# A change to a kernel

A Trainium2 kernel in Tile. Each change is traced through the code before it is run; then its result is given, and at the end why.

## The inputs

From the reference program:

~~~python
kernel_name = 'mk_gnn_preln_d1_gnn_r8_98e71b'
_drawn_inputs = setup_inputs
def setup_inputs(seed: int=0):
    np.random.seed(seed)
    _w = jnp.asarray
    def _rec_inputs():
        import jax
        import jax.numpy as jnp
        _gk = jax.random.key(seed)
        x = -0.0005121 + 1.001 * jax.random.normal(jax.random.fold_in(_gk, 1), (12500, 64), jnp.float32)
        _s = jax.random.randint(jax.random.fold_in(_gk, 2), (100000,), 0, 12500, jnp.int32)
        _d = jax.random.randint(jax.random.fold_in(_gk, 3), (100000,), 0, 12500, jnp.int32)
        _loop = jnp.arange(12500, dtype=jnp.int32)
        src = jnp.concatenate([_s, _d, _loop])
        dst = jnp.concatenate([_d, _s, _loop])
        _o = jnp.argsort(dst, stable=True)
        src = src[_o]
        dst = dst[_o]
        edge_weight1 = jax.random.uniform(jax.random.fold_in(_gk, 12), (212500, 1), jnp.float32, 0.0, 0.999999)
        return (x, src, dst, edge_weight1)
    x, src, dst, edge_weight1 = _rec_inputs()
    def _L0_gnn_setup():
        import jax, jax.numpy as jnp
        import numpy as np
        N_NODES = 6250
        N_EDGES = 100000
        NODE_NF = 64
        HIDDEN_NF = 128
        def _linear_params(key, fan_in, fan_out):
            kw, kb = jax.random.split(key)
            bound = 1.0 / np.sqrt(fan_in)
            W = jax.random.uniform(kw, (fan_in, fan_out), minval=-bound, maxval=bound, dtype=jnp.float32)
            b = jax.random.uniform(kb, (fan_out,), minval=-bound, maxval=bound, dtype=jnp.float32)
            return (W, b)
        key = jax.random.key(seed)
        ks = jax.random.split(key, 8)
        h = jax.random.normal(ks[0], (N_NODES, NODE_NF), dtype=jnp.float32)
        row = jax.random.randint(ks[1], (N_EDGES,), 0, N_NODES)
        col = jax.random.randint(ks[2], (N_EDGES,), 0, N_NODES)
        dist = jax.random.uniform(ks[3], (N_EDGES, 1), dtype=jnp.float32)
        eW1, eb1 = _linear_params(ks[4], 2 * NODE_NF + 1, HIDDEN_NF)
        eW2, eb2 = _linear_params(ks[5], HIDDEN_NF, HIDDEN_NF)
        nW1, nb1 = _linear_params(ks[6], HIDDEN_NF + NODE_NF, HIDDEN_NF)
        nW2, nb2 = _linear_params(ks[7], HIDDEN_NF, NODE_NF)
        return {'h': h, 'row': row, 'col': col, 'dist': dist, 'eW1': eW1, 'eb1': eb1, 'eW2': eW2, 'eb2': eb2, 'nW1': nW1, 'nb1': nb1, 'nW2': nW2, 'nb2': nb2}
    _L0_gnn_all = _L0_gnn_setup()
    _L0_gnn_in = {k: v for k, v in _L0_gnn_all.items() if k in ('eW1', 'eb1', 'eW2', 'eb2', 'nW1', 'nb1', 'nW2', 'nb2')}
    del _L0_gnn_all
    return {'x': x, 'src': src, 'dst': dst, 'edge_weight1': edge_weight1, 'L0_gnn_eW1': _L0_gnn_in['eW1'], 'L0_gnn_eb1': _L0_gnn_in['eb1'], 'L0_gnn_eW2': _L0_gnn_in['eW2'], 'L0_gnn_eb2': _L0_gnn_in['eb2'], 'L0_gnn_nW1': _L0_gnn_in['nW1'], 'L0_gnn_nb1': _L0_gnn_in['nb1'], 'L0_gnn_nW2': _L0_gnn_in['nW2'], 'L0_gnn_nb2': _L0_gnn_in['nb2']}
def setup_inputs(seed=0):
    import zlib
    import numpy as np
    out = dict(_drawn_inputs(seed))
    spreads = {}
    factors = {'edge_weight1': 43.543, 'L0_gnn_eb1': 2.706, 'L0_gnn_nb1': 4.602}
    for name, (base, spread) in spreads.items():
        noise = np.random.default_rng([zlib.crc32(name.encode()), seed]).standard_normal(out[name].shape)
        drawn = base * np.exp(spread * noise) if base else spread * noise
        out[name] = jnp.asarray(drawn.astype(out[name].dtype))
    for name, factor in factors.items():
        out[name] = (out[name] * factor).astype(out[name].dtype)
    return out
~~~

## The kernel

This version passes the check below. Parts that the changes do not touch are left out, as marked.

~~~python
import itertools
from contextlib import ExitStack
import concourse.bass as bass
import concourse.tile as tile
from concourse import mybir
from concourse._compat import with_exitstack
from concourse.masks import make_identity
F32 = mybir.dt.float32
F32R = mybir.dt.float32r
F16 = mybir.dt.float16
BF16 = mybir.dt.bfloat16
I32 = mybir.dt.int32
AF = mybir.ActivationFunctionType
OP = mybir.AluOpType
AX = mybir.AxisListType
PSUM = bass.MemoryType.PSUM
DRAM = bass.MemoryType.DRAM
P = 128
L = 125
WL = 60
STEP = 25
SPAN = 3 * STEP + WL
FEW = 12
HB = 64
BLK = 1024
HALF = BLK // 2
TB = BLK // P
PAIR = 2 * BLK
G = 4
# ... lines 30 to 33 left out
ENDS = [P * sum(n for n, _, _ in LEVELS[: w + 1]) for w in range(len(LEVELS))]
SURE = [end - spare for end, (_, _, spare) in zip(ENDS, LEVELS)]
ROWS = ENDS[-1]
# ... lines 37 to 41 left out
def rows_of(ap, parts):
    return bass.AP(tensor=ap.tensor, offset=ap.offset, ap=[[0, parts], [1, ap.shape[-1]]])
def halves(ap):
    return ap.bitcast(F32R)
@with_exitstack
def tile_gnn(ctx: ExitStack, tc: tile.TileContext, x, src, dst, ew, eW1, eb1, eW2, eb2, nW1, nb1, nW2, nb2, out):
    nc = tc.nc
    N, D = x.shape
    H = eW2.shape[0]
    E = src.shape[0]
    assert D == 64 and H == P and N % L == 0
    NB = N // L
    assert NB % G == 0 and NB <= P
    NP = -(-E // PAIR)
    LAST = E - (NP - 1) * PAIR
    PAD = PAIR - LAST
    assert LEVELS[-1][1] == -(-E // BLK) and PAD < BLK and PAD % FEW == 0 and (-PAD) % HALF >= FEW
    const = ctx.enter_context(tc.tile_pool(name="const", bufs=1))
    dram = ctx.enter_context(tc.tile_pool(name="dram", bufs=1, space=DRAM))
    q = dram.tile([(NB * CAP + 1) * P, W], F32, name="q")
    zeros = const.tile([ZP, P * G * W // ZP], F32, name="zeros")
    nc.gpsimd.memset(zeros, 0.0)
    quads = q[: NB * ROWS, :].rearrange("(b s) w -> b (s w)", s=G * ROWS)
    fills = [
        (w, B, r)
        for w, (_, _, spare) in enumerate(LEVELS)
        for r in range(SURE[w], ENDS[w], P)
        for B in range(0, NB // G, ZB)
    ]
    ready_at = {w: FILL0 + FILL_EACH * i + FILL_LATE for i, (w, _, _) in enumerate(fills)}
    filled = {w: [] for w in ready_at}
    def fill(w, B, r):
        part = quads[B : B + ZB, r * G * W : min(r + P, ENDS[w]) * G * W].rearrange("b (r n) -> r b n", r=ZP)
        i = nc.scalar.dma_start(part, zeros[:, None, : part.shape[-1]].to_broadcast(list(part.shape))).ins
        for group in ("rows", "loads"):
            tc.declare_no_dep(i, group=group, reason="rows of ranks that lie before the empty slots")
        tc.add_to_no_dep_group(f"fills{w}", i)
        filled[w].append(i.name)
    def rows16(dma, to, of):
        for part in (slice(0, 112), slice(112, L)):
            dma(to[part], of[part])
# ... lines 83 to 88 stand in the diff
    nc.vector.tensor_copy(identb, ident)
    part_i = const.tile([P, 1], I32, name="part_i")
    nc.gpsimd.iota(part_i, pattern=[[0, 1]], base=0, channel_multiplier=1)
    part = const.tile([P, 1], F32, name="part")
    nc.vector.tensor_copy(part, part_i)
    part1 = const.tile([P, 1], F32, name="part1")
    nc.vector.tensor_scalar(part1, part, 1.0, None, op0=OP.add)
    nodes_i = const.tile([P, L], I32, name="nodes_i")
    nc.gpsimd.iota(nodes_i, pattern=[[1, L]], base=1, channel_multiplier=0)
    nodes1 = const.tile([P, L], F32, name="nodes1")
    nc.vector.tensor_copy(nodes1, nodes_i)
    diff = const.tile([P, P], I32, name="diff")
    nc.gpsimd.iota(diff, pattern=[[1, P]], base=0, channel_multiplier=-1)
    w1 = const.tile([P, 2, H], F32, name="w1")
    w1n = const.tile([P, H], F32, name="w1n")
# ... lines 104 to 120 stand in the diff
    nc.vector.scalar_tensor_tensor(same, plus, -float(HB), part, op0=OP.mult, op1=OP.add)
    nc.vector.tensor_scalar(plus, same, float(WL + 2), None, op0=OP.is_equal)
    nc.vector.scalar_tensor_tensor(same, plus, -1e6, same, op0=OP.mult, op1=OP.add)
# ... lines 124 to 131 stand in the diff
    nc.vector.tensor_scalar(since, diff, 0.5, float(G), op0=OP.is_lt, op1=OP.mult)
    earlier = const.tile([P, TB, TB], BF16, name="earlier")
    nc.vector.memset(earlier, 0.0)
    for j in range(1, TB):
# ... lines 136 to 141 stand in the diff
    tb = dram.tile([P * NB, 2 * H], F32, name="tb")
    ews = dram.tile([2, NP, 2, 2, HALF], F32, name="ews")
    rowsD = const.tile([NP, 2, 2, HALF], BF16, name="rowsD")
    tb0 = dram.tile([P * NE, 2 * H], F32, name="tb0")
    ta_buckets, tb_buckets = (t.rearrange("(l b) f -> l b f", b=NB) for t in (ta, tb))
    def product(s, hr, ps, tag, to):
        abs_ = []
        for a in range(2):
            half = slice(a * D, (a + 1) * D)
            ab = ps.tile([P, G // 2, H], F32, name="ab", tag=tag)
            for i in range(G // 2):
                nc.tensor.matmul(ab[:, i], hr[half, i, :], w1[half, s, :], start=True, stop=True)
            abs_.append(ab)
        to = to.rearrange("l (i a) k h -> l a k i h", a=2)
        for a in range(2):
            nc.scalar.copy(halves(to[:, a, 0]), abs_[a])
# ... lines 158 to 211 stand in the diff
    wk = ctx.enter_context(tc.tile_pool(name="wk", bufs=2))
    cnt = ctx.enter_context(tc.tile_pool(name="cnt", bufs=1))
    qsp = ctx.enter_context(tc.tile_pool(name="qs", bufs=8))
    top = ctx.enter_context(tc.tile_pool(name="to", bufs=6))
    with ExitStack() as work:
        mm = work.enter_context(tc.tile_pool(name="mm", bufs=4, space=PSUM))
        p2p = work.enter_context(tc.tile_pool(name="p2", bufs=2, space=PSUM))
        sgp = work.enter_context(tc.tile_pool(name="sg", bufs=1, space=PSUM))
        work.enter_context(
            tc.manual_schedule(
                engines={mybir.EngineType.PE, mybir.EngineType.DVE, mybir.EngineType.Activation, mybir.EngineType.SP}
            )
        )
        misc = sgp.tile([P, 2 * NB + L], F32, name="misc")
        upto, numbers, spots = misc[:, :NB], misc[:, NB : 2 * NB], misc[:, 2 * NB :]
        nc.tensor.matmul(upto, before, none, start=True, stop=True)
        nc.vector.tensor_scalar(numbers, nodes1[:, :NB], -1.0, None, op0=OP.add)
        nc.vector.tensor_copy(spots, nodes1)
        zone = const.tile([P, NB], F32, name="zone")
        nc.vector.tensor_scalar(zone, nodes1[:, :NB], -(0.5 + G / 2), 1.0 / G, op0=OP.add, op1=OP.mult)
        nc.vector.tensor_scalar(zone, zone, float(3 * 2**22), None, op0=OP.add)
        nc.vector.tensor_scalar(zone, zone, -float(3 * 2**22), None, op0=OP.add)
        nc.vector.scalar_tensor_tensor(zone, zone, float(ROWS * G - G), numbers, op0=OP.mult, op1=OP.add)
        nc.vector.tensor_copy(upto, zone)
        blk, lists, ranked, summed = {}, {}, {}, {}
        nblocks = -(-E // BLK)
        needed = [min(w for w, (_, end, _) in enumerate(LEVELS) if s < end) for s in range(nblocks)]
        def load_rows(s):
            if s < nblocks:
                p, g = s // 2, s % 2
                if g == 0:
                    for a in range(2):
                        at = a * HB + WL
                        nc.sync.dma_start(extras[p % 2][at : at + 2], ews[:, p, :, a])
        def spread(s):
            if s < nblocks:
                p, g = s // 2, s % 2
                bc = mm.tile([P, HALF], F32, name="bc", tag="mm")
                for a in range(2):
                    of = identb[:NP, p : p + 1].to_broadcast([NP, HB])
                    nc.tensor.matmul(bc[a * HB : (a + 1) * HB], of, rowsD[:, a, g], start=True, stop=True)
                lists[s] = bc
        def load(s):
            if s < nblocks:
                p, g = s // 2, s % 2
                win = wins[p % NW]
                table, end = (tb0, NE * P) if s < EARLY else (tb, NB * P)
                assert s < EARLY or len(done_b) == NB // G
                if g == 0:
                    at = nc.sync.value_load(base_i[:, p : p + 1], min_val=0, max_val=end - SPAN)
                    for a in range(2):
                        rows = table[bass.ds(at, SPAN), :]
                        of = [[2 * H, WL], [4 * STEP * H, 2], [1, 2 * H]]
                        of = bass.AP(tensor=rows.tensor, offset=rows.offset + 2 * a * STEP * H, ap=of)
                        nc.sync.dma_start(win[a * HB : a * HB + WL, :, a].rearrange("p g k h -> p g (k h)"), of)
                blk[s] = [win[:, g], ld.tile([P, HALF], F32, name="pick")]
            load_rows(s + 1)
        def count(s):
            if s >= nblocks:
                return
            win, pick = blk[s]
# ... lines 273 to 313 left out
            to = top.tile([P, TB], I32, name="to")
# ... lines 315 to 319 left out
        def counted(s):
# ... lines 321 to 327 left out
            for limit, op in limits:
                u = wk.tile([1, NB + 1], F32, name="u")
                nc.vector.tensor_tensor(u[:, :NB], upto[:1], zone[:1], op=OP.subtract)
                nc.vector.tensor_scalar(u[:, :NB], u[:, :NB], float(G * limit), None, op0=op)
                nc.vector.tensor_reduce(u[:, NB:], u[:, :NB], AX.X, OP.max)
                nc.vector.tensor_tensor(bad[:1, 1:2], bad[:1, 1:2], u[:, NB:], op=OP.add)
            if closed and LEVELS[needed[s]][2]:
                nc.vector.scalar_tensor_tensor(upto, zone, float(G * ENDS[needed[s]]), upto, op0=OP.add, op1=OP.max)
        def send(s):
            p, g = s // 2, s % 2
            win, pick = blk.pop(s)
            n = min(BLK, E - s * BLK)
            nt = -(-n // P)
            two = [2 if G + t < nt else 1 for t in range(min(G, nt))]
            to = ranked.pop(s)
            places = locE[:, g * TB : (g + 1) * TB, p].rearrange("p (a i t) -> p i t a", a=2, i=2)
            for i in range(2):
                mine = [(t, k) for t, k in enumerate(two) if t // 2 == i]
                qp = mm.tile([P, 2, 2, H], F32, name="qp", tag="mm")
                for t, k in mine:
                    for v in range(2):
                        nc.tensor.matmul(
                            qp[:, t % 2, :k],
                            halves(pick[:, t * P : (t + 1) * P]),
                            halves(win[:, :k, v]),
# ... lines 353 to 356 left out
                same = [(slice(0, 2), 2)] if mine == [(2 * i, 2), (2 * i + 1, 2)] else [
                    (slice(t % 2, t % 2 + 1), k) for t, k in mine
                ]
                for ts, k in same:
                    nc.scalar.copy(qs[:, ts, :k, :H], qp[:, ts, :k, :])
                for ts, k in same:
                    at = places[:, i, ts, :k]
                    nc.scalar.copy(qs[:, ts, :k, H:], at[:, :, :, None].to_broadcast(list(at.shape) + [W - H]))
                for a in range(2):
                    for t in range(2 * i, 2 * i + 2):
# ... lines 367 to 370 left out
                        ins = nc.gpsimd.indirect_dma_start(
                            out=q[:],
                            out_offset=bass.IndirectOffsetOnAxis(ap=to[:k, j : j + 1], axis=0),
                            in_=qs[:k, t % 2, a, :],
                            in_offset=None,
                        ).ins
                        tc.declare_no_dep(ins, group="rows", reason="each edge has a row of its own")
                        tc.declare_no_dep(ins, group="loads", reason="loaded ranks were full before")
                        for w in filled:
                            if s < ready_at[w]:
                                tc.declare_no_dep(ins, group=f"fills{w}", reason="ranks before the empty slots")
                            for zeroed in filled[w] if s >= ready_at[w] else []:
                                tc.add_manual_dep(ins, zeroed, AFTER)
                        tc.add_to_no_dep_group("rows", ins)
                        tc.add_to_no_dep_group(f"rows{needed[s]}", ins)
# ... lines 386 to 391 stand in the diff
                i, rest = divmod(s - FILL0, FILL_EACH)
                if rest == 0 and 0 <= i < len(fills):
                    fill(*fills[i])
# ... lines 395 to 400 stand in the diff
                    pending[needed[s]] -= 1
                    yield
        batches = [(w, B, n) for w, (n, _, _) in enumerate(LEVELS) for B in range(NB // G)]
        steps = [(w, B, n, g) for w, B, n in batches for g in range(n)]
        PIECES = 1 + TB // G
        pending = [needed.count(w) for w in range(len(LEVELS))]
        batch, st = {}, {}
        most = max(n for _, _, n in batches)
        def fetch(i):
            if i >= len(batches):
                return
            c, B, n = batches[i]
            assert not any(pending[: c + 1])
            at = B * G * ROWS + G * (ENDS[c] - n * P)
            qt = ld2.tile([P, G * most, W], F32, name="qt")
            ins = nc.sync.dma_start(
                qt[:, : G * n, :].rearrange("p j w -> p (j w)"),
                q[at : at + G * n * P, :].rearrange("(p j) w -> p (j w)", p=P),
# ... lines 419 to 423 left out
            batch[c, B] = [qt, None, None]
            if c == len(LEVELS) - 1:
                node_in[B] = nodes_in(B, ndp[0])
        def fetch_a(i):
            if i >= len(batches):
                return
            c, B, n = batches[i]
            while B not in done_a:
                next(feed)
            a = lda.tile([P, G, 2 * H], F32, name="a")
            nc.sync.dma_start(a, ta_buckets[:, B * G : B * G + G])
            batch[c, B][1] = a
        def of(k):
            c, B, n, g = steps[k]
            return batch[c, B], [((g * G + t) % n * G + (g * G + t) // n, (g * G + t) // n) for t in range(G)]
        def s_turn(k):
            tops = st[k]["one"].rearrange("p g l -> p (g l)").bitcast(BF16)
            lr = mm.tile([L, G, P], F32, name="lr", tag="mm")
            for t in range(G):
                nc.tensor.matmul(lr[:, t, :], tops[:, 2 * t * L + 1 : 2 * (t + 1) * L : 2], identb, start=True, stop=True)
            st[k]["lr"] = lr
        def s_one_t(k):
            oneT = wk.tile([L, G, P], F32, name="oneT")
            nc.scalar.copy(halves(oneT), st[k].pop("lr"))
            st[k]["oneT"] = oneT
        def s_pt(k):
            (qt, a, _), tiles = of(k)
            oneT = st[k].pop("oneT")
            pt = mm.tile([P, G, P], F32, name="pt", tag="mm")
            for t, (j, _) in enumerate(tiles):
                nc.tensor.matmul(
                    pt[:, t, :], qt[:, j, :H], ident, is_transpose=True, start=t == 0, stop=False, skip_group_check=True
                )
            for b, same in itertools.groupby(range(G), lambda t: tiles[t][1]):
                same = list(same)
                cols = slice(same[0], same[-1] + 1)
# ... lines 460 to 471 left out
            c, B, n, g = steps[k]
# ... lines 473 to 475 left out
        def s_one(k):
            (qt, _, _), tiles = of(k)
            c, B, n, g = steps[k]
            wide = [P, G // n, n, L]
            loc = qt[:, : G * n, H : H + 1].rearrange("p (j b) w -> p b j w", b=G)
            one = ones_.tile([P, G, L], F32, name="one")
# ... lines 482 to 492 left out
        def s_p2(k):
            e1, p2 = st[k].pop("e1"), st[k].pop("p2")
            for t in range(G):
                nc.tensor.matmul(
                    p2[:, t, :], e1[:, t, :], w2, start=False, stop=t == G - 1, skip_group_check=True
                )
            e2 = wk.tile([P, G, H], F32, name="e2")
            nc.scalar.activation(e2, p2, AF.Silu)
            st[k]["e2"] = e2
        def s_seg(k):
            c, B, n, g = steps[k]
            item, tiles = of(k)
            if g == 0:
                item[2] = sgp.tile([P, G, L], F32, name="seg")
            e2, one = st[k].pop("e2"), st[k].pop("one")
            for t, (j, b) in enumerate(tiles):
                nc.tensor.matmul(item[2][:, b, :], e2[:, t, :], one[:, t, :], start=j < G, stop=j >= G * (n - 1))
        def s_add(k):
            c, B, n, g = steps[k]
            if g < n - 1:
                return
            v = aggT[:, B * G : B * G + G, :]
            seg = batch.pop((c, B))[2]
            if c == 0:
                nc.vector.tensor_copy(v, seg)
            else:
                nc.vector.tensor_tensor(v, v, seg, op=OP.add)
            if c == len(LEVELS) - 1:
                tails.append(nodes(B, *node_in.pop(B), mm, ndp[1], "mm"))
# ... lines 522 to 526 left out
        def norm(xs, n):
            xs = xs[:, :n, :]
            wide = [P, n, D]
            mean = fp.tile([P, NE], F32, name="mean")[:, :n]
            nc.vector.tensor_reduce(mean, xs, AX.X, OP.add)
            nc.vector.tensor_scalar(mean, mean, 1.0 / D, None, op0=OP.mult)
            cen = fp1.tile([P, NE, D], F32, name="cen")[:, :n]
            nc.vector.tensor_tensor(cen, xs, mean[:, :, None].to_broadcast(wide), op=OP.subtract)
            nc.scalar.activation(xs, cen, AF.Square)
            yield
            var = fp.tile([P, NE], F32, name="var")[:, :n]
            nc.vector.tensor_reduce(var, xs, AX.X, OP.add)
            nc.vector.tensor_scalar(var, var, 1.0 / D, EPS, op0=OP.mult, op1=OP.add)
            nc.scalar.activation(var, var, AF.Sqrt)
            yield
            nc.vector.reciprocal(var, var)
            nc.vector.scalar_tensor_tensor(xs, cen, 0.0, var[:, :, None].to_broadcast(wide), op0=OP.max, op1=OP.mult)
            yield
        def turned(xs, g):
            ht = mm.tile([P, G // 2, P], F32, name="ht", tag="mm")
            for i in range(G // 2):
                nc.tensor.transpose(
                    ht[:, i, :], xs[:, g + 2 * i : g + 2 * i + 2, :].rearrange("p j d -> p (j d)"), ident
                )
            hr = fp.tile([P, G // 2, P], F32, name="hr")
            nc.scalar.copy(hr, ht)
            return hr
        def first_rows(g):
            hr = turned(x0, g)
            yield
# ... lines 557 to 563 stand in the diff
        def loaded(b0, n, xs):
            for part_ in (slice(0, 112), slice(112, L)):
                nc.sync.dma_start(xs[part_, :n, :], x_rows[part_, b0 : b0 + n, :])
            yield
        def normed(b0, n, xs):
            yield from norm(xs, n)
            yield
            ready.add(b0)
        def products(b0, g, xs):
            assert b0 in ready
            b = b0 + g
            hr = turned(xs, g)
# ... lines 576 to 582 stand in the diff
            got = fp.tile([P, G, 2, H], F32, name="got", tag="rows")
            yield from product(1, hr, mm, "mm", got)
            yield
            nc.sync.dma_start(tb_buckets[:, b : b + G, :], got.rearrange("p g k h -> p g (k h)"))
            done_b.append(b // G)
            yield
        def turns(todo, width):
            todo, doing = [x if type(x) is tuple else (None, x) for x in todo], []
            while todo or doing:
                if todo and len(doing) < width and (todo[0][0] is None or todo[0][0] in ready):
                    doing.append(todo.pop(0)[1])
                for d in list(doing):
                    if next(d, 0) == 0:
                        doing.remove(d)
                    else:
                        yield
        def destinations():
            lim = lp.tile([NP, 1], F32, name="lim")
            nc.vector.tensor_scalar(lim, part[:NP], EARLY / 2 - 0.5, float((NB - NE) * P), op0=OP.is_gt, op1=OP.mult)
            nc.vector.tensor_scalar(lim, lim, float(NE * P - SPAN), None, op0=OP.add)
            nc.scalar.copy(f, dstR)
            yield
            nc.vector.tensor_scalar(lo[:, 0:1], fv[:, 0, 0:1], lim, None, op0=OP.min)
            lot = mm.tile([1, NP], F32, name="lot", tag="mm")
            nc.tensor.transpose(lot, lo[:, 0:1], ident[:NP, :NP])
            for h in range(1, 4):
                nc.vector.tensor_scalar(lo[:, h : h + 1], lo[:, 0:1], float(h * STEP), None, op0=OP.add)
            yield
            nc.scalar.copy(base_i, lot)
            for g in range(2):
                nc.vector.tensor_tensor(
                    rowsD[:, :, g, :],
                    fv[:, 2 * g : 2 * g + 2, :],
# ... lines 616 to 622 stand in the diff
            yield
# ... lines 624 to 629 stand in the diff
                for k0 in range(h * TB, (h + 1) * TB, 4):
                    tr = mm.tile([P, 4, NP], F32, name="tr", tag="mm")
                    for k in range(4):
                        nc.tensor.transpose(tr[:, k, :], v[:, (k0 + k) * P : (k0 + k + 1) * P], ident[:NP, :NP])
                    nc.scalar.add(to[:, k0 : k0 + 4, :], tr, 1.0 if to is locE else 0.0)
                    yield
        def edge_weights():
            nc.scalar.copy(halves(ewH), ewR)
            nc.gpsimd.tensor_tensor(ewR, ewR, ewH, op=OP.subtract)
            for i, v in enumerate((ewH, ewR)):
                nc.sync.dma_start(ews[i], v.rearrange("p (g a e) -> p g a e", g=2, a=2))
            yield
        def checks():
            ends = lp.tile([NP, 2, 4], F32, name="ends")
            for i, (op, sign, limit) in enumerate(((OP.max, 1.0, WL - 0.5), (OP.min, -1.0, 0.5))):
                nc.vector.tensor_reduce(ends[:, i, :], fv, AX.X, op)
                nc.vector.tensor_tensor(ends[:, i, :], ends[:, i, :], lo, op=OP.subtract)
                nc.vector.tensor_scalar(ends[:, i, :], ends[:, i, :], sign, limit, op0=OP.mult, op1=OP.is_gt)
                yield
            nc.vector.tensor_reduce(bad[:NP, 0:1], ends.rearrange("p i g -> p (i g)"), AX.X, OP.max)
            yield
        def groups():
            starts = list(range(0, NB, CH))
            size = lambda b0: min(CH, NB - b0)
            of = [(b0, size(b0), xss[i % len(xss)]) for i, b0 in enumerate(starts)]
            todo = [loaded(*of[0]), loaded(*of[1]), normed(*of[0])]
            for i, b0 in enumerate(starts):
                if i + 2 < len(starts):
                    todo.append((b0, loaded(*of[i + 2])))
                todo += [(b0, products(b0, g, of[i][2])) for g in range(0, size(b0), G)]
                if i + 1 < len(starts):
# ... lines 661 to 706 stand in the diff
                for _ in range(4):
                    next(feed, None)
        aggp = ctx.enter_context(tc.tile_pool(name="aggp", bufs=1))
        aggT = aggp.tile([P, NB, L], F32, name="aggT")
        b2f = aggp.tile([P, G, H], F32, name="b2f")
        eb2r = b2f[0:1, 0, :]
        for t in range(G):
            nc.sync.dma_start(b2f[0:1, t, :], rows_of(eb2, 1))
        for _ in range(2):
            p2 = p2p.tile([P, G, H], F32, name="p2")
            nc.tensor.matmul(p2, ones, b2f[0:1], start=True, stop=True)
            nc.scalar.copy(b2f, p2)
        ld2 = work.enter_context(tc.tile_pool(name="ld2", bufs=NQ))
        lda = work.enter_context(tc.tile_pool(name="lda", bufs=NA))
        ones_ = work.enter_context(tc.tile_pool(name="ones", bufs=NO))
# ... lines 722 to 726 left out
        for done in range(1, goal_of(0) + 1):
            next(pieces)
            for _ in range(3):
# ... lines 730 to 740 left out
        at = 0
        for k in range(first, len(steps) + 2):
            for s in turn:
                if s is None:
                    while len(marks) > 1 and at >= marks[1][0]:
                        marks.pop(0)
                    if len(marks) > 1:
                        (t0, n0), (t1, n1) = marks[:2]
                        goal = n0 + (n1 - n0) * (at + 1 - t0) / (t1 - t0)
# ... lines 750 to 752 left out
                    at += 1
                    for _ in range(2):
                        if not ndp and next(feed, 0) == 0:
                            feeding.close()
                            for name, bufs in (("nd_in", NQ + 2), ("nd", 2)):
                                ndp.append(work.enter_context(tc.tile_pool(name=name, bufs=bufs, side="right")))
                    if tails and next(tails[0], 0) == 0:
                        tails.pop(0)
                else:
                    f, ahead = s
                    if 0 <= k + ahead < len(steps):
                        f(k + ahead)
# ... lines 765 to 779 stand in the diff
        with tc.tile_pool(name="fin", bufs=2) as fin, tc.tile_pool(name="fps", bufs=4, space=PSUM) as fps:
            for B in range(NB // G):
                for _ in nodes(B, *nodes_in(B, fin), fps, fin, "fps"):
                    pass
def general_sums(tc, N, E, NB, H, src, dst, ew, ta, tb, aggT, w1d_row, eb1, w2, ident, ones, eb2r, part):
    nc = tc.nc
    NR = -(-(N + P) // P)
    ET = E // P
    with ExitStack() as ctx:
        gd = ctx.enter_context(tc.tile_pool(name="gd", bufs=1, space=DRAM))
        gc = ctx.enter_context(tc.tile_pool(name="gc", bufs=1))
        gw = ctx.enter_context(tc.tile_pool(name="gw", bufs=1))
        gp = ctx.enter_context(tc.tile_pool(name="gp", bufs=1, space=PSUM))
        sums = gd.tile([NR * P, H], F32, name="sums")
        w1d = gc.tile([P, H], F32, name="w1d")
        nc.sync.dma_start(w1d, rows_of(w1d_row, P))
        eb1b = gc.tile([P, H], F32, name="eb1b")
        nc.sync.dma_start(eb1b, rows_of(eb1, P))
# ... lines 798 to 802 left out
        diff = gc.tile([P, P], I32, name="diff")
        nc.gpsimd.iota(diff, pattern=[[1, P]], base=0, channel_multiplier=-1)
        before = gc.tile([P, P], F32, name="before")
        nc.vector.tensor_scalar(before, diff, 0.0, None, op0=OP.is_lt)
        spare = gc.tile([P, 1], F32, name="spare")
        nc.vector.tensor_scalar(spare, part, float(N), None, op0=OP.add)
        def tile_of(at, n):
            col = lambda v: v[bass.ds(at, n)].rearrange("(p o) -> p o", o=1)
            si = gw.tile([P, 1], I32, name="si")
            nc.sync.dma_start(si[:n], col(src))
            di = gw.tile([P, 1], I32, name="di")
            nc.sync.dma_start(di[:n], col(dst))
            w = gw.tile([P, 1], F32, name="w")
            nc.sync.dma_start(w[:n], ew[bass.ds(at, n), :])
            pre = gw.tile([P, H], F32, name="gpre")
            nc.vector.tensor_scalar(pre[:n], w1d[:n], w[:n], None, op0=OP.mult)
            nc.vector.tensor_tensor(pre[:n], pre[:n], eb1b[:n], op=OP.add)
            for k, (idx, table) in enumerate(((si, ta[:]), (di, tb[:]))):
                got = gw.tile([P, 2 * H], F32, name=f"got{k}")
                nc.gpsimd.indirect_dma_start(
# ... lines 823 to 825 left out
                    in_offset=bass.IndirectOffsetOnAxis(ap=idx[:n, :], axis=0),
                )
                nc.vector.tensor_tensor(got[:n, :H], got[:n, :H], got[:n, H:], op=OP.add)
                nc.vector.tensor_tensor(pre[:n], pre[:n], got[:n, :H], op=OP.add)
            sf = gw.tile([P, 1], F32, name="gsf")
            nc.vector.tensor_copy(sf[:n], si[:n])
            srow = gp.tile([P, P], F32, name="srow")
            nc.tensor.transpose(srow[:n, :n], sf[:n].to_broadcast([n, n]), ident[:n, :n])
            same = gw.tile([P, P], F32, name="same")
            nc.vector.tensor_tensor(same[:n, :n], srow[:n, :n], sf[:n].to_broadcast([n, n]), op=OP.is_equal)
# ... lines 836 to 839 left out
            to = gw.tile([P, 1], F32, name="gto")
# ... lines 841 to 853 left out
            ps = gp.tile([P, H], F32, name="gps")
            nc.tensor.matmul(ps[:n], same[:n, :n], e2[:n], start=True, stop=True)
            add = gw.tile([P, H], F32, name="gadd")
# ... lines 857 to 868 left out
        for b in range(NB):
            sb = gw.tile([L, H], F32, name="sb")
# ... lines 871 to 898 left out
~~~

## The check

Each version is built for the chip and then run in the instruction-level simulator with its race detector on. The run must end, and the outputs must be finite and agree with the reference within bounds. A version can fail by a data race, a semaphore race, a deadlock, NaN or inf, wrong values, a read of memory that it has not written, or a refusal by the build. The simulator fills memory that was never written with NaN and refuses most reads of bytes that still belong to an earlier tile. Tile gives a tile its slot at its first write; tiles of one tag take their slots in the order in which the code first writes them, while other ready work may be reordered; a deadlock over slots is found when the kernel is built.

## Change 1, to the kernel above

~~~diff
--- before.py
+++ after.py
@@ -83,6 +83,36 @@
     CH = 12
     NE, EARLY = 16, 30
     x_rows = x.rearrange("(l b) d -> l b d", b=NB)
+    feeding, listing = ExitStack(), ExitStack()
+    fp = feeding.enter_context(tc.tile_pool(name="fp", bufs=3, side="right"))
+    fp1 = feeding.enter_context(tc.tile_pool(name="fp1", bufs=1, side="right"))
+    lp = listing.enter_context(tc.tile_pool(name="lists", bufs=1, side="right"))
+    xss = [fp1.tile([P, CH, D], F32, name=f"xs{i}") for i in range(3)]
+    x0 = lp.tile([P, NE, D], F32, name="x0")
+    srcR = lp.tile([NP, PAIR], I32, name="srcR")
+    dstR = lp.tile([NP, PAIR], I32, name="dstR")
+    f, sf, t = (lp.tile([NP, PAIR], F32, name=n) for n in ("f", "sf", "t"))
+    fv = f.rearrange("p (g e) -> p g e", e=HALF)
+    lo = lp.tile([NP, 4], F32, name="lo")
+    ewR, ewH = (lp.tile([NP, PAIR], F32, name=n) for n in ("ewR", "ewH"))
+    nc.vector.memset(srcR[96:NP, LAST:], N)
+    nc.vector.memset(ewR[96:NP, LAST:], 0.0)
+    ones = const.tile([1, P], F32, name="ones")
+    nc.vector.memset(ones, 1.0)
+    warm = const.tile([1, 1], F32, name="warm")
+    nc.scalar.activation(warm, ones[:, 0:1], AF.Sqrt)
+    nc.sync.dma_start(x0, x[: NE * P, :].rearrange("(p j) d -> p j d", j=NE))
+    vec = lambda v, lo_, n, m: bass.AP(tensor=v.tensor, offset=v.offset + lo_, ap=[[m, n], [1, m]])
+    for to, v in ((srcR, src), (dstR, dst), (ewR, ew)):
+        for p0, p1 in ((0, 96), (96, NP - 1)):
+            nc.sync.dma_start(to[p0:p1, :], vec(v, p0 * PAIR, p1 - p0, PAIR))
+        nc.sync.dma_start(to[NP - 1 : NP, :LAST], vec(v, (NP - 1) * PAIR, 1, LAST))
+    last = bass.AP(tensor=dst.tensor, offset=dst.offset + E - FEW, ap=[[PAD, 1], [0, PAD // FEW], [1, FEW]])
+    nc.scalar.dma_start(dstR[NP - 1 : NP, LAST:].rearrange("p (r e) -> p r e", e=FEW), last)
+    three = const.tile([3, H], F32, name="three")
+    three2 = const.tile([3, 2, H], F32, name="three2")
+    nc.scalar.dma_start(three[0:2, :], rows_of(eW1[2 * D : 2 * D + 1, :], 2))
+    nc.scalar.dma_start(three[2:3, :], rows_of(eb1, 1))
     ident = const.tile([P, P], F32, name="ident")
     make_identity(nc, ident)
     identb = const.tile([P, P], BF16, name="identb")
@@ -104,17 +134,6 @@
     for a in range(2):
         half = slice(a * D, (a + 1) * D)
         nc.gpsimd.dma_start(w1[half, :, :], eW1[: 2 * D, :].rearrange("(s k) f -> k s f", s=2))
-        nc.gpsimd.dma_start(w1n[half, :], nW1[:D, :])
-    w2 = const.tile([P, H], F32, name="w2")
-    nc.gpsimd.dma_start(w2, eW2)
-    w1g = const.tile([P, H], F32, name="w1g")
-    nc.gpsimd.dma_start(w1g, nW1[D:, :])
-    w2n = const.tile([P, D], F32, name="w2n")
-    nc.gpsimd.dma_start(w2n, nW2)
-    nb1c = const.tile([P, 1], F32, name="nb1c")
-    nc.gpsimd.dma_start(nb1c, bass.AP(tensor=nb1.tensor, offset=nb1.offset, ap=[[1, P], [1, 1]]))
-    nb2b = const.tile([P, D], F32, name="nb2b")
-    nc.gpsimd.dma_start(nb2b, rows_of(nb2, P))
     same = const.tile([P, 1], F32, name="same")
     plus = const.tile([P, 1], F32, name="plus")
     nc.vector.tensor_scalar(plus, part, HB - 0.5, None, op0=OP.is_gt)
@@ -124,8 +143,6 @@
     extras = [const.tile([P, 2, HALF], F32, name=f"extra{i}") for i in range(2)]
     for extra in extras:
         nc.vector.tensor_copy(extra, plus[:, :, None].to_broadcast([P, 2, HALF]))
-    ones = const.tile([1, P], F32, name="ones")
-    nc.vector.memset(ones, 1.0)
     before = const.tile([P, P], BF16, name="before")
     nc.vector.tensor_scalar(before, diff, 0.5, float(G), op0=OP.is_gt, op1=OP.mult)
     since = const.tile([P, P], BF16, name="since")
@@ -136,6 +153,7 @@
         nc.vector.memset(earlier[:, j, :j], float(G))
     none = const.tile([P, NB], BF16, name="none")
     nc.vector.memset(none, 0.0)
+    flag_i = const.tile([1, 1], I32, name="flag_i")
     bad = const.tile([P, 2], F32, name="bad")
     nc.vector.memset(bad, 0.0)
     ta = dram.tile([P * NB, 2 * H], F32, name="ta")
@@ -158,54 +176,59 @@
         yield
         for a in range(2):
             nc.vector.tensor_tensor(to[:, a, 1], abs_[a], to[:, a, 0], op=OP.subtract)
-    hd = dram.tile([P, NB // 2, P], F32, name="hd")
+    own = dram.tile([P, NB // G, G * L], F32, name="own")
     bkt = const.tile([P, 2 * TB, NP], BF16, name="bkt")
     locE = const.tile([P, 2 * TB, NP], BF16, name="locE")
     base_i = const.tile([1, NP], I32, name="base_i")
     NW = 3
     wins = [const.tile([P, 2, 2, 2, H], F32, name=f"win{i}") for i in range(NW)]
-    three = const.tile([3, H], F32, name="three")
-    three2 = const.tile([3, 2, H], F32, name="three2")
-    nc.gpsimd.dma_start(three[0:2, :], rows_of(eW1[2 * D : 2 * D + 1, :], 2))
-    nc.gpsimd.dma_start(three[2:3, :], rows_of(eb1, 1))
     for win in wins:
         nc.vector.memset(win, 0.0)
-    def last_rows_of_wins():
-        nc.vector.tensor_copy(halves(three2[:, 0, :]), three)
-        nc.vector.tensor_tensor(three2[:, 1, :], three, three2[:, 0, :], op=OP.subtract)
-        for win in wins:
-            for a in range(2):
-                at = a * HB + WL
-                for g in range(2):
-                    nc.gpsimd.dma_start(win[at : at + 3, g, a], three2)
+    nc.vector.tensor_copy(halves(three2[:, 0, :]), three)
+    nc.vector.tensor_tensor(three2[:, 1, :], three, three2[:, 0, :], op=OP.subtract)
+    for win in wins:
+        for a in range(2):
+            at = a * HB + WL
+            for g in range(2):
+                nc.gpsimd.dma_start(win[at : at + 3, g, a], three2)
+    for xs in xss:
+        nc.gpsimd.memset(xs, 0.0)
+    w2 = const.tile([P, H], F32, name="w2")
+    nc.gpsimd.dma_start(w2, eW2)
+    w1g = const.tile([P, H], F32, name="w1g")
+    nc.gpsimd.dma_start(w1g, nW1[D:, :])
+    w2n = const.tile([P, D], F32, name="w2n")
+    nc.gpsimd.dma_start(w2n, nW2)
+    nb1c = const.tile([P, 1], F32, name="nb1c")
+    nc.gpsimd.dma_start(nb1c, bass.AP(tensor=nb1.tensor, offset=nb1.offset, ap=[[1, P], [1, 1]]))
+    nb2b = const.tile([P, D], F32, name="nb2b")
+    nc.gpsimd.dma_start(nb2b, rows_of(nb2, P))
+    for a in range(2):
+        nc.gpsimd.dma_start(w1n[a * D : (a + 1) * D, :], nW1[:D, :])
     out_rows = out.rearrange("(l b) d -> l b d", b=NB)
     def nodes_in(B, sb):
         b = B * G
         xr = sb.tile([L, G, D], F32, name="xr")
         rows16(nc.sync.dma_start, xr, x_rows[:, b : b + G, :])
         nc.gpsimd.tensor_tensor(xr, xr, nb2b[:L, None, :].to_broadcast([L, G, D]), op=OP.add)
-        hr = sb.tile([P, G // 2, P], F32, name="hrn")
-        nc.sync.dma_start(hr, hd[:, b // 2 : b // 2 + G // 2, :])
-        return xr, hr
-    def nodes(B, xr, hr, ps, sb, tag):
+        zo = sb.tile([P, G * L], F32, name="zo")
+        nc.sync.dma_start(zo, own[:, B, :])
+        return xr, zo
+    def nodes(B, xr, zo, ps, sb, tag):
         b = B * G
-        zs = sb.tile([P, 2, G // 2, L], F32, name="zs")
-        z = [ps.tile([P, G // 2, L], F32, name="z", tag=tag) for _ in range(2)]
-        for a in range(2):
-            nc.tensor.matmul(z[a], w1g, aggT[:, b + a : b + G : 2, :], start=True, stop=False)
-        for a in range(2):
-            half = slice(a * D, (a + 1) * D)
-            nc.tensor.matmul(z[a], w1n[half, :], hr[half, :, :L], start=False, stop=True)
-        for a in range(2):
-            nc.scalar.activation(zs[:, a], z[a], AF.Silu, bias=nb1c)
+        z = ps.tile([P, G * L], F32, name="z", tag=tag)
+        nc.tensor.matmul(z, w1g, aggT[:, b : b + G, :].rearrange("p t l -> p (t l)"), start=True, stop=True)
+        nc.vector.tensor_tensor(zo, z, zo, op=OP.add)
+        zs = sb.tile([P, G, L], F32, name="zs")
+        nc.scalar.activation(zs.rearrange("p t l -> p (t l)"), zo, AF.Silu, bias=nb1c)
+        yield
         yield
         o = ps.tile([L, G, D], F32, name="o", tag=tag)
         for t in range(G):
-            nc.tensor.matmul(o[:, t, :], zs[:, t % 2, t // 2, :], w2n, start=True, stop=True)
+            nc.tensor.matmul(o[:, t, :], zs[:, t, :], w2n, start=True, stop=True)
         yield
         os_ = sb.tile([L, G, D], F32, name="os")
         nc.vector.tensor_tensor(os_, o, xr, op=OP.add)
-        yield
         rows16(nc.sync.dma_start, out_rows[:, b : b + G, :], os_)
     NQ, NA, NO = 4, 3, 5
     ld = ctx.enter_context(tc.tile_pool(name="ld", bufs=3))
@@ -386,6 +409,14 @@
                         last_rows[s] = ins
                 yield
         last_rows = {}
+        def flagged():
+            s = wk.tile([P, 1], F32, name="s")
+            nc.vector.tensor_tensor(s, bad[:, 0:1], bad[:, 1:2], op=OP.add)
+            turned_ = mm.tile([1, P], F32, name="turned", tag="mm")
+            nc.tensor.transpose(turned_, s, ident)
+            m = wk.tile([1, 1], F32, name="m")
+            nc.vector.tensor_reduce(m, turned_, AX.X, OP.max)
+            nc.vector.tensor_copy(flag_i, m)
         def send_all(s0, s1):
             for s in range(s0, s1):
                 load(s + 2)
@@ -395,6 +426,7 @@
                 for j, _ in enumerate(itertools.zip_longest(send(s), count(s + 1))):
                     if s + 1 == nblocks and j == 1:
                         counted(s)
+                        flagged()
                     pending[needed[s]] -= j == PIECES - 1
                     yield
                 if s + 1 == nblocks:
@@ -557,7 +589,7 @@
             got = fp.tile([P, G, 2, H], F32, name="got", tag="rows")
             yield from product(1, hr, mm, "mm", got)
             yield
-            nc.scalar.dma_start(
+            nc.sync.dma_start(
                 tb0.rearrange("(p j) f -> p j f", j=NE)[:, g : g + G, :], got.rearrange("p g k h -> p g (k h)")
             )
             yield
@@ -576,7 +608,13 @@
             yield
             rows_a = fp.tile([P, G, 2, H], F32, name="rows_a", tag="rows")
             yield from product(0, hr, mm, "mm", rows_a)
-            nc.sync.dma_start(hd[:, b // 2 : (b + G) // 2, :], hr)
+            zo = mm.tile([P, 2, G // 2, L], F32, name="zo", tag="mm")
+            for a in range(2):
+                half = slice(a * D, (a + 1) * D)
+                nc.tensor.matmul(zo[:, a], w1n[half, :], hr[half, :, :L], start=True, stop=True)
+            zos = fp1.tile([P, G // 2, 2, L], F32, name="zos")
+            nc.scalar.copy(zos.rearrange("p i a l -> p a i l"), zo)
+            nc.sync.dma_start(own[:, b // G, :], zos.rearrange("p i a l -> p (i a l)"))
             yield
             nc.sync.dma_start(ta_buckets[:, b : b + G, :], rows_a.rearrange("p g k h -> p g (k h)"))
             done_a.append(b // G)
@@ -616,7 +654,7 @@
                     lo[:, 2 * g : 2 * g + 2, None].to_broadcast([NP, 2, HALF]),
                     op=OP.subtract,
                 )
-            yield
+                yield
         def sources(h):
             of = slice(h * BLK, (h + 1) * BLK)
             nc.scalar.copy(sf[:, of], srcR[:, of])
@@ -624,6 +662,7 @@
             nc.vector.tensor_scalar(t[:, of], sf[:, of], 0.5 - NB / 2, 1.0 / NB, op0=OP.add, op1=OP.mult)
             nc.vector.tensor_scalar(t[:, of], t[:, of], float(3 * 2**22), None, op0=OP.add)
             nc.vector.tensor_scalar(t[:, of], t[:, of], -float(3 * 2**22), None, op0=OP.add)
+            yield
             nc.vector.scalar_tensor_tensor(sf[:, of], t[:, of], -float(NB), sf[:, of], op0=OP.mult, op1=OP.add)
             yield
             for v, to in ((sf, bkt), (t, locE)):
@@ -661,46 +700,22 @@
                     todo.insert(len(todo) - size(b0) // G + 1, normed(*of[i + 1]))
             return todo
         done_a, done_b, ready = [], [], set()
-        feeding = ExitStack()
-        fp = feeding.enter_context(tc.tile_pool(name="fp", bufs=3, side="right"))
-        fp1 = feeding.enter_context(tc.tile_pool(name="fp1", bufs=1, side="right"))
-        xss = [fp1.tile([P, CH, D], F32, name=f"xs{i}") for i in range(3)]
-        for xs in xss:
-            nc.gpsimd.memset(xs, 0.0)
-        with tc.tile_pool(name="lists", bufs=1, side="right") as lp:
-            x0 = lp.tile([P, NE, D], F32, name="x0")
-            nc.sync.dma_start(x0, x[: NE * P, :].rearrange("(p j) d -> p j d", j=NE))
-            srcR = lp.tile([NP, PAIR], I32, name="srcR")
-            dstR = lp.tile([NP, PAIR], I32, name="dstR")
-            f, sf, t = (lp.tile([NP, PAIR], F32, name=n) for n in ("f", "sf", "t"))
-            fv = f.rearrange("p (g e) -> p g e", e=HALF)
-            lo = lp.tile([NP, 4], F32, name="lo")
-            ewR, ewH = (lp.tile([NP, PAIR], F32, name=n) for n in ("ewR", "ewH"))
-            nc.vector.memset(ewR[96:NP, LAST:], 0.0)
-            nc.vector.memset(srcR[96:NP, LAST:], N)
-            vec = lambda v, lo_, n, m: bass.AP(tensor=v.tensor, offset=v.offset + lo_, ap=[[m, n], [1, m]])
-            last = bass.AP(tensor=dst.tensor, offset=dst.offset + E - FEW, ap=[[PAD, 1], [0, PAD // FEW], [1, FEW]])
-            nc.scalar.dma_start(dstR[NP - 1 : NP, LAST:].rearrange("p (r e) -> p r e", e=FEW), last)
-            for to, v, queue in ((dstR, dst, nc.scalar), (srcR, src, nc.sync), (ewR, ew, nc.sync)):
-                queue.dma_start(to[NP - 1 : NP, :LAST], vec(v, (NP - 1) * PAIR, 1, LAST))
-                for p0, p1 in ((0, 96), (96, NP - 1)):
-                    queue.dma_start(to[p0:p1, :], vec(v, p0 * PAIR, p1 - p0, PAIR))
-            lists_, rows_ = destinations(), norm(x0, NE)
-            for part_ in (lists_, rows_, lists_, rows_, rows_, lists_):
+        with listing:
+            todo = groups()
+            for _ in range(2):
+                list(todo.pop(0))
+            lists_, rows_, src0, src1, weights = destinations(), norm(x0, NE), sources(0), sources(1), edge_weights()
+            made = [first_rows(g) for g in range(0, NE, G)]
+            order = [rows_, src0, rows_, src0, rows_, made[0], src0, lists_, made[0], src0, made[1], made[0], made[0]]
+            order += [src0, made[1], lists_, made[2], made[1], made[1], src0, lists_, made[2], weights, made[3], made[2], made[2]]
+            order += [src0, made[3], lists_, src1, made[3], made[3], src1, src1, src1, src1, src1, src1]
+            for part_ in order:
                 next(part_)
-            last_rows_of_wins()
-            todo = groups()
-            for _ in turns([sources(0), edge_weights()] + [first_rows(g) for g in range(0, NE, G)], 3):
-                pass
             load(0)
             load_rows(0)
             for _ in count(0):
                 pass
-            for _ in range(2):
-                list(todo.pop(0))
             load(1)
-            for _ in sources(1):
-                pass
             rest = turns(todo, 3)
             feed = itertools.chain(itertools.islice(rest, 48), checks(), rest)
             for _ in send_all(0, 2 * FIRST):
@@ -765,15 +780,6 @@
         for t in tails:
             for _ in t:
                 pass
-    flag_i = const.tile([1, 1], I32, name="flag_i")
-    with tc.tile_pool(name="fl", bufs=1) as fl, tc.tile_pool(name="flp", bufs=1, space=PSUM) as flp:
-        fp = flp.tile([1, P], F32, name="fp")
-        s = fl.tile([P, 1], F32, name="s")
-        nc.vector.tensor_tensor(s, bad[:, 0:1], bad[:, 1:2], op=OP.add)
-        nc.tensor.transpose(fp, s, ident)
-        m = fl.tile([1, 1], F32, name="m")
-        nc.vector.tensor_reduce(m, fp, AX.X, OP.max)
-        nc.vector.tensor_copy(flag_i, m)
     flag = nc.values_load(flag_i[0:1, 0:1], min_val=0, max_val=1000)
     with tc.If(flag > 0):
         general_sums(tc, N, E, NB, H, src, dst, ew, ta, tb, aggT, eW1[2 * D : 2 * D + 1, :], eb1, w2, ident, ones, eb2r, part)
~~~

### Trace

1. Hunks in order.
- H1: pools `fp`, `fp1`, `lp`, their tiles, pad memsets, `ones`, new `warm`, input DMAs and `three` loads move to the top. `dstR` bodies move to `nc.sync`, `three` to `nc.scalar`.
- H2, H3: weight loads and `ones` removed from their old places.
- H4: `flag_i` declared early.
- H5: DRAM `hd` replaced by `own` [128, 25, 500]; `three2` and window rows inlined; weight loads placed after them; `nodes_in` loads `zo`; `nodes` uses one PSUM `z` [128, 500].
- H6, H7: `flagged()` added, called after `counted(s)`; touches `bad`, tag "mm", `flag_i`.
- H8: `tb0` store moves to `nc.sync`.
- H9: `products` forms `zo` in PSUM tag "mm", copies it to `zos` (`fp1`), stores to `own`.
- H10, H11: yields changed in `destinations` and `sources`.
- H12: prologue driven by a fixed `order` list.
- H13: final flag block removed.

2. Constants. N=12500, L=125, NB=100, E=212500, NP=ceil(212500/2048)=104, LAST=212500-103*2048=1556, PAD=492=41*12. nblocks=208.

3. H1. Are pad columns written? `memset(srcR[96:NP, LAST:], N)` precedes the DMAs; rows 96..102 are then overwritten in full, row 103 in `:LAST`. `dstR[103, 1556:]` comes from `last`, disjoint from `:LAST`. Overlapping writes are on pool tiles and Tile orders them. `warm` reads `ones` after its memset. `three` is f32 to f32, so no cast is needed; the Trainium skill, "DMA: Bandwidth & Descriptors", ties only cast and accumulate to GpSimd. `dst` is int32 into an I32 tile. Pool stack on the right: `fp`, `fp1`, `lp` opened in order, `lp` closed first by `with listing:`. All legal.

4. H5 windows. `three2` is written by `tensor_copy` and `tensor_tensor` after the loads of step 3; the row DMAs follow `memset(win, 0.0)` and write rows 60..62 and 124..126. `w1n` halves are written before the first `products`, in trace order.

5. H9, shape. `zo` is [128, 2, 2, 125] f32: 500 columns, 2000 bytes, one bank. `zo[:, 0]` is columns 0..249, `zo[:, 1]` columns 250..499, both on partitions 0..127. Both use `start=True, stop=True`; the second clears bits, not data, and nothing accumulates. Index order: `zos[p, i, a, l]` flattens to t=2i+a, and `turned` puts bucket `g+2i+a` on half a of `hr[:, i]`, matching `aggT[:, b+t]`. Values agree.

6. H9, operands. For a=0, `w1n[0:64, :]` and `hr[0:64, :, :L]`; for a=1, `w1n[64:128, :]` and `hr[64:128, :, :L]`. The Trainium skill, "TensorE: Matmul & The Clock Gate", states that the row of the tile position follows the start partition of `lhsT` and `rhs`, and that matmuls in distinct row groups run concurrently. So the two matmuls are different row tiles, rows 0 and 64. Do they write the same bank and quadrants? Yes: one tile `zo`, one bank, all four quadrants.

7. Does anything separate them? They stand back to back in `for a in range(2)` with no instruction or yield between. In-order completion is not exclusion: the overlap is in time. The Trainium skill, "PSUM — Partial Sum Buffer", states that different row tiles cannot access one bank at the same time, that software must synchronise them, and that two such writes raise the collision error at four or more f32 columns per matmul; here there are 250. Tile gives two TensorE instructions queue order only. The code elsewhere avoids this case: `product` allocates `ab` inside the `a` loop, and the old `nodes` had `z = [ps.tile(...) for _ in range(2)]`. `spread` shares `bc`, but both its matmuls start at partition 0 and write different quadrants. The new `zo` is a bank conflict on every trip, b=0, 48 and 96 alike.

8. Is something met before it, at build? The `order` list must not exhaust a generator. `norm` has 3 yields; `rows_` appears 3 times. `destinations` has 1+1+2=4 yields after H10; `lists_` appears 4 times. `sources(h)`: the printed yields are the new one, the one after `scalar_tensor_tensor`, and 2 lists times 2 values of `k0`, giving 6; `src0` and `src1` each appear 7 times. The hunk headers leave one unprinted line between `nc.scalar.copy(sf[:, of], ...)` and the first `tensor_scalar` (657+7=664 printed last, 665 starts the next hunk only if the offset allows): H10 covers new lines 654..660 and H11 starts at 662, so line 661 is left out. That line is not shown; a yield there makes 7. `first_rows` has yields 1+1 (in `product`)+1+1=4, and each `made[i]` appears 4 times. `weights` appears once for one yield.

9. Slots of tag "mm", 4 banks, across the yields of `order`. `ht` is released by `scalar.copy(hr, ht)` in the same step. Two `ab` live from step 2 to step 3 of each `made`. `made[0]` step 2, then `src0` (`tr`), `made[1]` step 1 (`ht`), `made[0]` step 3: `tr` and `ht` are freed in their own steps. `made[1]` step 2, `lists_` step 2 (`lot`, held to step 3), `made[2]` step 1 (`ht`): 2+1+1=4, then `made[1]` step 3 frees two. The count never passes 4.

10. In `products`, `zo` is allocated after `product` has issued its subtracts and is freed by the copy in the same step. `zos` has one slot; its store is traced at once, so the next write waits only on that DMA. Growth is 2000 bytes per partition, against 1024 bytes of `hrn` replaced by 2000 of `zo` in `nd_in` with 6 slots, about 6 KiB more; the total cannot be formed from the printed lines.

11. Prologue reads. `load(0)` needs `base_i` (third `lists_` step), `tb0` (fourth step of each `made`), `rowsD` (steps 3 and 4) and `ews` (`weights`); all are traced in `order` before `load(0)`. `checks()` reads `fv` and `lo` within 48 feed steps plus 3; `FIRST` is left out. `own[:, B, :]` is stored before `done_a.append`, and `fetch_a` waits on `done_a`; `nodes_in` runs at the last level.

12. H5 `nodes`. `z` is 500 columns, one bank, one matmul. `tensor_tensor(zo, z, zo)` has one PSUM input and one SBUF input, legal. `z` is consumed before the first yield. In the `tc.If` branch `nodes_in` reloads `zo`, so the in-place add does not repeat.

13. H6, H7, H13. `flagged()` runs at s=207, j=1, after `counted(s)` adds to `bad[:1, 1:2]`; `checks` wrote `bad[:NP, 0:1]` earlier. `turned_` is consumed in the same call. `values_load` reads `flag_i` afterwards. The removed block carried its own data waits.

14. Weighing. The printed lines show one certain fault: two matmuls from row tiles 0 and 64 into the single bank of `zo`, unordered beyond queue order, first met at the first `products` call. Space and the yield count of `sources` rest on unprinted lines and rank below. The forecast is a PSUM bank conflict reported as a data race; the remaining chance is that the conflict goes unreported or is refused at build.

Verdict before the run: it fails with a data race (chance of passing: 22 in 100).

### Result

The version failed with a data race.

~~~text
PsumBankConflict: PSUM bank conflict (core 0): PE WRITE(zo_537) and the earlier PE WRITE(zo_537) both use PSUM bank 3, partitions 0-31, and nothing orders them: the earlier instruction is PE instruction #88 and engine PE is only synchronized with PE instructions through #83. PSUM collision: two Tensor Engine matmuls from different row tiles (stationary operands at SBUF partitions 0 and 64, tiling mode 64x128) write the same PSUM bank quadrant (partitions 0-127 and 0-127) without ordering. The PE array runs different row tiles of one tiling mode concurrently; on trn2 this is NRT error 1004 (PSUM_COLLISION) at 4 or more fp32 columns per matmul and silently wrong sums at 1-2 columns.
Prior Instruction I-538 :  PE Matmult wait:S[DVE_49]>=86 out=[dt.float32@zo_537_set:[[500, 128], [1, 250]]] in=[dt.float32@hr_513_set:[[256, 64], [128, 2], [1, 125]], dt.float32@w1n_125_set:[[128, 64], [1, 128]]] start_tensor_calc=True stop_tensor_calc=True tile_size=(64, 128) tile_position=(0, 0)  update:S[PE_49]++1
Current Instruction I-539 :  PE Matmult wait:S[DMASW4_49]>=48 out=[dt.float32@zo_537_set+250:[[500, 128], [1, 250]]] in=[dt.float32@hr_513_set+16384:[[256, 64], [128, 2], [1, 125]], dt.float32@w1n_125_set+8192:[[128, 64], [1, 128]]] start_tensor_calc=True stop_tensor_calc=True tile_size=(64, 128) tile_position=(64, 0)  update:S[PE_49]++1
~~~

## Trying a fix

Steps 6 and 7 found it: I-538 at tile_position (0, 0) and I-539 at (64, 0) each write 250 columns of `zo_537` in bank 3. PE is synchronized only through #83, while I-538 is #88. Each row tile needs its own PSUM tile, as in `product`.

~~~diff
--- before.py
+++ after.py
@@ -609,10 +609,10 @@
             rows_a = fp.tile([P, G, 2, H], F32, name="rows_a", tag="rows")
             yield from product(0, hr, mm, "mm", rows_a)
-            zo = mm.tile([P, 2, G // 2, L], F32, name="zo", tag="mm")
+            zos = fp1.tile([P, G // 2, 2, L], F32, name="zos")
             for a in range(2):
                 half = slice(a * D, (a + 1) * D)
-                nc.tensor.matmul(zo[:, a], w1n[half, :], hr[half, :, :L], start=True, stop=True)
-            zos = fp1.tile([P, G // 2, 2, L], F32, name="zos")
-            nc.scalar.copy(zos.rearrange("p i a l -> p a i l"), zo)
+                zo = mm.tile([P, G // 2, L], F32, name="zo", tag="mm")
+                nc.tensor.matmul(zo, w1n[half, :], hr[half, :, :L], start=True, stop=True)
+                nc.scalar.copy(zos[:, :, a, :], zo)
             nc.sync.dma_start(own[:, b // G, :], zos.rearrange("p i a l -> p (i a l)"))
             yield
~~~

Each half now writes its own bank, and a reused bank waits for the copy of its former tile. `zos` keeps its order t = 2i + a. SBUF size and yields are unchanged. Every `products` call takes one more slot of tag "mm", but each is freed by a copy in the same step, so a slot deadlock is unlikely. The larger risk is a second fault later in the run, which stopped at an early matmul. Chance of passing: 83 in 100.

The patched version passed the check.

The run confirms the cure: each half has its own PSUM tile, and a slot used again waits for its copy. The slot risk did not come true. The version was not run on a chip. The patch keeps the change; it makes two copies into `zos` instead of one and takes one more slot of tag "mm" in each `products` call. No other printed place has this slip: `product` and the old `nodes` use separate tiles, and both matmuls of `spread` start at partition 0.

## Why change 1 failed

The rule that decides the case is in the message and on the PSUM page that step 7 names: different row tiles must not write one bank at once, and disjoint columns do not help. Before the change, `nodes` ran the same operand halves, protected by two tiles, `z = [ps.tile(...) for _ in range(2)]`.

On a chip the fault would be real, though neither version was run on one. The same page gives error 1004 from four fp32 columns per matmul, well below what these write.

The trace in hindsight. Steps 6 and 7 decided it. Step 8 is false on one point, and step 14 repeats it. Step 11 is loose on another.

Step 8 called a line of `sources` not shown and left open whether it is a yield, and step 14 said that the yield count rests on unprinted lines. That line is printed in the kernel: it is the `yield` at old line 623, between the two parts that stand in the diff, and new line 661. It makes the count 7 from the code alone. The numbers 657, 664 and 665 in the parenthesis of step 8 match no hunk header. The kernel was built and ran, so seven `next` calls did not exhaust the generator.

Step 10 left the space total open. The build accepted it, and the patched version keeps the same SBUF tiles. Step 11 said that `load(0)` needs `rowsD` and `ews`. In the printed code `spread` reads `rowsD` and `load_rows(0)` reads `ews`; both are still written in `order` before they are read, so its conclusion stands. Step 11 also rested on the left-out `FIRST` and on where `nodes_in` runs; the patched version leaves those lines unchanged and passes. The doubt in step 14, an unreported conflict or a refusal at build, is settled: the simulator reported it.

To carry over. When a change merges matmul outputs into one PSUM tile, compare the start partitions of the operands of all matmuls that write it. If they are different row tiles of one tiling mode writing the same quadrants of one bank, each needs its own bank, or a wait or an explicit drain between them, even with disjoint columns and `start=True`.
